# A change to a kernel

A Trainium2 kernel in raw Bass. Each change is traced through the code before it is run; then its result is given, and at the end why.

## The inputs

From the reference program:

~~~python
kernel_name = 'mk_adaln_d1_jaxref_r4_1ace7e'
~~~

The reference program's inputs, by name, type and shape:

~~~text
L0_attn_hidden_states: float32 [4, 512, 1024]
L0_attn_in_proj_w: float32 [1024, 4096]
L0_attn_conv_w: float32 [2048, 4]
L0_attn_conv_b: float32 [2048]
L0_attn_x_proj_w: float32 [96, 2048]
L0_attn_dt_proj_w: float32 [2048, 64]
L0_attn_dt_bias: float32 [2048]
L0_attn_A_log: float32 [2048, 16]
L0_attn_D_param: float32 [2048]
L0_attn_out_proj_w: float32 [1024, 2048]
L0_attn_dt_ln_w: float32 [64]
L0_attn_B_ln_w: float32 [16]
L0_attn_C_ln_w: float32 [16]
L0_ffn_W_res: float32 [16, 1024]
L0_ffn_W_pre: float32 [4, 1024]
L0_ffn_W_post: float32 [4, 1024]
L0_ffn_H_res_base: float32 [4, 4]
L0_ffn_H_pre_base: float32 [4]
L0_ffn_H_post_base: float32 [4]
L0_ffn_gate: float32 [1]
L0_ffn_W_branch: float32 [256, 256]
L0_c: float32 [4, 1024]
L0_wmod: float32 [1024, 6144]
~~~

## The kernel

This version passes the check below. Parts that the changes do not touch are left out, as marked.

~~~python
from contextlib import ExitStack
import concourse.bass as bass
from concourse import mybir
F32 = mybir.dt.float32
ALU = mybir.AluOpType
ACT = mybir.ActivationFunctionType
AX = mybir.AxisListType.X
P = 128
B, T, H = 4, 512, 1024
DIN, N, K, R = 2048, 16, 4, 64
TT = T // P
KH = H // P
KD = DIN // P
NT = B * TT
E = R + 2 * N
S, C = 4, 256
NL = S * S + 2 * S
NG = KD // 4
ITERS, REFRESH = 50, 16
TAU = 0.1
EPS_LN, EPS_RMS, EPS_FFN = 1e-5, 1e-6, 1.1920929e-07
G_MIN = 0.25
STEP = 4
VR = 4
HR = 8
F_TAP, F_BIAS, F_C, F_W = 16, 20, 21, 25
LENT = (1, 3)
LEND_AT, ADD_AT = (15, 6), (2, 10)
OWN_SUMS = 4 * NG - len(LENT)
CR_V, CR_SCAN, CR_TH, CR_STT, CR_PROJ = 32, 8, 8, 4, 4
class Steps:
    def __init__(self, eng, sem):
        self.eng, self.sem, self.base, self.n, self.outer = eng, sem, 0, 0, []
    def mark(self, ins):
        ins.then_inc(self.sem, 1)
        self.n += 1
    def done(self):
        return self.base + self.n
    def link(self, ins):
        self.mark(ins)
        self.eng.wait_ge(self.sem, self.done())
    def enter(self, turn, per):
        start = self.done()
        self.outer.append((start, self.base))
        self.base, self.n = start + turn * per, 0
        self.top = self.base
    def leave(self, turns, per):
        start, _ = self.outer.pop()
        self.base, self.n = start + turns * per, 0
def build(nc, x, ident, w_in, conv_w, conv_b, x_proj, dt_proj, dt_bias, A_log, D_param, w_out,
          dt_ln, B_ln, C_ln, W_res, W_pre, W_post, res_base, pre_base, post_base, gate, W_branch,
          c_cols, w_mod, out):
    z_s = nc.dram_tensor("z_s", (B, KD, P, T), F32).ap()
    xc_s = nc.dram_tensor("xc_s", (B, KD, P, T), F32).ap()
    b_s = nc.dram_tensor("b_s", (B, N, T), F32).ap()
    mod_s = nc.dram_tensor("mod_s", (B, 6 * H), F32).ap()
    x1_s = nc.dram_tensor("x1_s", (B, TT, P, H), F32).ap()
    with ExitStack() as ctx:
        def sb(name, shape):
            return ctx.enter_context(nc.sbuf_tensor(name, shape, F32))
        def sem(name):
            return ctx.enter_context(nc.semaphore(name))
# ... lines 63 to 76 left out
        idn = sb("idn", [P, P])
        cols = sb("cols", [P, N + 1, F_W])
        kcur = sb("kcur", [P, 2, F_W])
        alog = sb("alog", [P, N, KD])
        cw = sb("cw", [P, KD, K])
        cb = sb("cb", [P, KD])
        dsc = sb("dsc", [P, KD])
        xpw = sb("xpw", [P, KD, E])
        dpw = sb("dpw", [R + 1, DIN])
        dtln = sb("dtln", [R, 1])
        blnw = sb("blnw", [P, 2 * N])
        wcat = sb("wcat", [P, KH, NL])
        base = sb("base", [P, NL])
        gcol = sb("gcol", [P, 4])
        wbr = sb("wbr", [P, C // P, C])
        ccol = sb("ccol", [P, KH, B])
        modc = sb("modc", [P, B, 2 * KH])
        mcur = sb("mcur", [P, 2 * KH])
        mv = sb("mv", [P, TT, 2])
        st = sb("st", [P, TT, 2, 6])
        sm = sb("sm", [P, NT, 4])
        mv2 = sb("mv2", [P, TT, 2])
        mv2all = sb("mv2all", [P, NT, 2])
        st2 = sb("st2", [P, TT, 2, 6])
        Lall = sb("Lall", [P, NT, NL + 1])
        ms = sb("ms", [P, TT, 4, 3])
        dtr = sb("dtr", [R + 1, T])
        ps = [ctx.enter_context(nc.psum_tensor(f"bank{i}", [P, T], F32)) for i in range(8)]
        names = """phase passed const_in modw0 modw1 modw2 modw3 mod_mm mod_tr mod_ev mod_rows mod_st silu_c modc_ready
            x_in0 x_in1 x_in2 x_in3 var_ready rstd_ready a_ready g_ready
            xn_done nt_done ne_done mc_ready
            w_in0 w_in1 w_in2 w_in3 proj_done tap_done conv_done thx_done xc_done thz_done z_done
            xc_st0 xc_st1 z_st0 z_st1 kcur_ready b_in0 b_in1 v_ready da_ready scan_done th_done stt_done lent_out lent_sum y_zero
            g_in0 g_in1 g_in2 g_in3 gt_done gate_done wo_in0 wo_in1 wo_in2 wo_in3 wo_done out_done row_in rows_in
            x1_done x1_st0 x1_st1 x1_st2 x1_st3 res_in half_done f_var f_rstd f_mul f_add f_sq f_tr f_ev f_mm f_lt f_lg f_lv
# ... lines 112 to 115 left out
        def slots(prefix, n):
            return [s[f"{prefix}{i}"] for i in range(n)]
        def barrier(eng, k):
            alone(eng, k)
            eng.drain().then_inc(s["phase"], 1)
            eng.wait_ge(s["phase"], 5 * (k + 1))
            alone(eng, k)
        def alone(eng, k=None):
            if not isinstance(k, int):
                eng.sem_inc(s["passed"], 1)
        def ph(b, i):
            return b * 2 + (3 + i)
        TAIL = 3 + 2 * B
        def lent(front, g, tt):
            return front and g in LENT and tt == TT - 1
        def sums_before(b, n, g, tt, front):
            if front:
                return (b * N + n) * OWN_SUMS + (g * 4 - sum(l < g for l in LENT) + tt)
            return (B - 1) * N * OWN_SUMS + n * (4 * NG) + g * 4 + tt
        x4 = hring[:].rearrange("p (q j) t -> p q (j t)", q=TT)
# ... lines 136 to 144 left out
        modr = u_sb[0:B].rearrange("p k t -> p (k t)")[:, 0:2 * H]
# ... lines 146 to 158 left out
        def gated(kt, tt):
            return y_sb[:, tt, kt * P:(kt + 1) * P]
        MOD_ORDER = [0, 1, 2, 3, 4, 5, 10, 11, 6, 7, 8, 9]
        MOD_SLOT = [0, 1, 2, 0, 2, 3, 0, 1, 2, 3, 2, 3]
        mod_slots = [dt_sb[:, 0:8], dt_sb[:, 8:16]] + [
            y_sb[:, 2 * r:2 * r + 2].rearrange("p a (b t) -> p (a b) t", t=T) for r in range(2)]
        MOD_EARLY = 4
        def mod_w(m):
            return mod_slots[MOD_SLOT[m]]
        def mod_load(m):
            return MOD_SLOT[:m + 1].count(MOD_SLOT[m])
        def mod_before(m):
            return max((i for i in range(m) if MOD_SLOT[i] == MOD_SLOT[m]), default=None)
        def mod_row(b, j):
            return mod_s[bass.ds(b, 1), j * H:(j + 1) * H].rearrange("o h -> (o h)").partition_broadcast(P)
        mixb = dt_sb[:, 0:8].rearrange("p (a b) t -> p a (b t)", a=TT)
        def skv(i, n):
            return dt_sb[:, i, 0:n]
# ... lines 177 to 185 left out
        TILES = [(b, tt) for b in (2, 3, 0, 1) for tt in range(TT)]
# ... lines 187 to 194 left out
        def _(sp):
            sp.sem_inc(s["xc_st0"], 16)
            sp.sem_inc(s["xc_st1"], 16)
            sp.sem_inc(s["z_st0"], 16)
            sp.sem_inc(s["z_st1"], 16)
            for tt in range(TT):
                sp.sem_inc(s[f"x1_st{tt}"], 32)
            consts = [(idn[:], ident), (ccol[:], c_cols), (alog[:], A_log), (cw[:], conv_w), (cb[:], conv_b),
                      (dsc[:], D_param), (xpw[:], x_proj), (dpw[0:R, :], dt_proj), (dpw[R:R + 1, :], dt_bias),
                      (dtln[:], dt_ln), (blnw[:, 0:N], B_ln.partition_broadcast(P)),
                      (blnw[:, N:2 * N], C_ln.partition_broadcast(P)),
                      (wcat[:, :, 0:S * S], W_res), (wcat[:, :, S * S:S * S + S], W_pre),
                      (wcat[:, :, S * S + S:NL], W_post),
                      (base[:, 0:S * S], res_base.partition_broadcast(P)),
                      (base[:, S * S:S * S + S], pre_base.partition_broadcast(P)),
                      (base[:, S * S + S:NL], post_base.partition_broadcast(P)),
                      (gcol[:, 0:1], gate.partition_broadcast(P)), (wbr[:], W_branch)]
            for dst, src in consts:
                sp.dma_start(dst, src).then_inc(s["const_in"], 16)
            modw = slots("modw", 4)
            def load_mod(m):
                if mod_before(m) is not None:
                    sp.wait_ge(s["mod_mm"], mod_before(m) + 1)
                sp.dma_start(mod_w(m), w_mod[MOD_ORDER[m]]).then_inc(modw[MOD_SLOT[m]], 16)
            x_in = slots("x_in", 4)
            def load_x(b):
                for tt in range(TT):
                    sp.dma_start(x4[:, tt, :], x[bass.ds(b, 1), tt].rearrange("o p h -> (o p) h")
                                 ).then_inc(x_in[tt], 16)
            w_slot = slots("w_in", 4)
# ... lines 225 to 227 left out
            def load_gate(b, kt):
                sp.wait_ge(s["gate_done"], b * KD + (kt + 1))
                for slot, src in ((gx[kt % 4], xc_s), (gz[kt % 4], z_s)):
                    sp.dma_start(slot, src[bass.ds(b, 1), kt].rearrange("o p t -> (o p) t")).then_inc(g_in[kt % 4], 16)
            b_in = slots("b_in", 2)
            def dram3(t, b, n):
                return t[bass.ds(b, 1), bass.ds(n, 1)].rearrange("o q p t -> (o q p) t")
            def load_w(b, i, par):
                f = b * N + i * 2 + par
                sp.wait_ge(s["proj_done"], f * 2 + 1)
                sp.dma_start(wring[:, 2 * par], w_in[bass.ds(i * 2 + par, 1)].rearrange("o p k c -> (o p) k c")
                             ).then_inc(w_slot[2 * par], 16)
                sp.wait_ge(s["proj_done"], f * 2 + 2)
                sp.dma_start(wring[:, 2 * par + 1], w_in[bass.ds(i * 2 + (KD + par), 1)].rearrange("o p k c -> (o p) k c")
                             ).then_inc(w_slot[2 * par + 1], 16)
            def store_front(b, i, par):
                f = b * N + i * 2 + par
                sp.wait_ge(s["xc_done"], f + 3)
                sp.dma_start(dram3(xc_s, b, i * 2 + par), xcb[:, par]).then_inc(xc_st[par], 16)
                sp.wait_ge(s["z_done"], f + 2)
                sp.dma_start(dram3(z_s, b, i * 2 + par), szb[:, par]).then_inc(z_st[par], 16)
            def load_b(b, i, par):
                n = b * N + i * 2 + par
                sp.wait_ge(s["v_ready"], n * KD + KD)
                sp.dma_start(bbc[:, par], b_s[bass.ds(b, 1), bass.ds(i * 2 + par, 1)]
                             .rearrange("o n t -> (o n t)").partition_broadcast(P)).then_inc(b_in[par], 16)
            def stores_end(b):
                for par in range(2):
                    sp.wait_ge(xc_st[par], b * (8 * 16) + 9 * 16)
                    sp.wait_ge(z_st[par], b * (8 * 16) + 9 * 16)
            def scan(b, front, k):
                def step(i, first):
                    for par in range(2):
                        if front:
                            load_w(b + 1, i, par)
                        if not first:
                            load_b(b, i, par)
                        if front and not first:
                            store_front(b + 1, i - 1, par)
# ... lines 267 to 280 left out
            def middle(b, k, gate=True, delta=True, ln=True):
                def load_wo(t):
                    sp.wait_ge(s["wo_done"], b * KD + (t + 1))
                    sp.dma_start(wring[:, t % 4].rearrange("p k c -> p (k c)"), w_out[t]
                                 ).then_inc(wo_in[t % 4], 16)
                def half_rows(t, tt, half):
                    return t[bass.ds(b, 1), tt].rearrange("o p h -> (o p) h")[:, 512 * half:512 * half + 512]
                def load_residual(half):
                    for tt in range(TT):
                        if half:
                            sp.wait_ge(x1_st[tt], b * 32 + 48)
                        sp.dma_start(xres[:, tt, :], half_rows(x, tt, half)).then_inc(s["res_in"], 16)
                def store_x1(half):
                    for tt in range(TT):
                        sp.wait_ge(s["x1_done"], b * 8 + (4 * half + tt + 1))
                        sp.dma_start(half_rows(x1_s, tt, half), xres[:, tt, :]).then_inc(x1_st[tt], 16)
                def load_u(q):
                    sp.dma_start(u_sb[:, 4 * q:4 * q + 4, :],
                                 xc_s[bass.ds(b + 1, 1), 4 * q:4 * q + 4].rearrange("o k p t -> (o p) k t")
                                 ).then_inc(u_in[q], 16)
# ... lines 301 to 321 left out
                if delta:
                    sp.wait_ge(s["n_ev"], b * 2 + 4)
                    sp.dma_start(b_s[bass.ds(b + 1, 1)].rearrange("o n t -> (o n) t"), bT).then_inc(s["bs_st"], 16)
                    sp.wait_ge(s["bs_st"], b * 16 + 32)
                if gate:
# ... lines 327 to 331 left out
                if not gate:
                    load_mod(10)
                    load_mod(11)
                    sp.wait_ge(s["mod_ev"], 12)
                    sp.wait_ge(s["mod_rows"], 2)
                    sp.dma_start(mod_s[:, 2 * H:6 * H], modg).then_inc(s["mod_st"], 16)
                    sp.wait_ge(s["mod_st"], 16)
                if delta:
                    load_b(b + 1, 0, 0)
                    load_b(b + 1, 0, 1)
                barrier(sp, k)
            load_x(0)
            for m in range(MOD_EARLY):
                load_mod(m)
            def front_step(i, first):
                for par in range(2):
                    load_w(0, i, par)
                    if not first:
                        store_front(0, i - 1, par)
            front_step(0, True)
            barrier(sp, 0)
            for m, (lo, hi) in enumerate(((1, 2), (2, 4), (4, 6), (6, N // 2))):
                load_mod(MOD_EARLY + m)
                with sp.Fori(lo, hi) as i:
                    front_step(i, False)
            for par in range(2):
                store_front(0, N // 2 - 1, par)
            stores_end(0)
            barrier(sp, 1)
            middle(-1, 2, gate=False)
            with sp.Fori(0, B - 2) as b:
                scan(b, True, ph(b, 0))
                middle(b, ph(b, 1))
            scan(B - 2, True, ph(B - 2, 0))
            middle(B - 2, ph(B - 2, 1), ln=False)
# ... lines 367 to 380 left out
            barrier(sp, TAIL)
            sp.sem_inc(s["phase"], 1)
            t3_in, t3_st = slots("t3_in", 2), slots("t3_st", 2)
            for k, (b, tt) in enumerate(TILES):
# ... lines 385 to 392 left out
                sp.wait_ge(s["t3_mix"], k + 5)
                sp.dma_start(out[b, tt], x1[r][:, tt, :]).then_inc(t3_st[r], 16)
            for r in range(2):
                sp.wait_ge(t3_st[r], 2 * 16 * TT)
        @block.tensor
        def _(pe):
            pe.wait_ge(s["const_in"], 16 * 20)
            for name, credit in (("proj_done", CR_PROJ), ("th_done", CR_TH), ("wo_done", 4)):
                pe.sem_inc(s[name], credit)
            pe.wait_ge(s["silu_c"], 1)
            modw = slots("modw", 4)
            def mod_turn(m):
                pe.wait_ge(modw[MOD_SLOT[m]], 16 * mod_load(m))
                if m >= 2:
                    pe.wait_ge(s["mod_ev"], m - 1)
                for k in range(KH):
                    mm = pe.matmul(ps[4 + m % 2][0:B, :], ccol[:, k, :], mod_w(m)[:, k, :], start=(k == 0), stop=(k == KH - 1))
                mm.then_inc(s["mod_mm"], 1)
            for m in range(MOD_EARLY):
                mod_turn(m)
            pe.wait_ge(s["mod_ev"], 4)
            for j in range(2 * KH):
                mm = pe.transpose(ps[2][:, j * B:(j + 1) * B], modr[:, j * P:(j + 1) * P], idn[0:B, 0:B])
            mm.then_inc(s["mod_tr"], 1)
            def turn_ln(b, h, bank, ring):
                pe.wait_ge(s["ne_done"], b * KH + (h + 5 - ring))
                for tt in range(TT):
                    if h == 0:
                        pe.wait_ge(s["xn_done"], b * TT + (tt + 1))
                    mm = pe.transpose(ps[bank][:, tt * P:(tt + 1) * P], x4[:, tt, h * P:(h + 1) * P], idn[:])
                mm.then_inc(s["nt_done"], 1)
            w_slot = slots("w_in", 4)
            def project(b, i, par, which, k0, k1):
                f = b * N + i * 2 + par
                if k0 == 0:
                    pe.wait_ge(w_slot[2 * par + which], b * (8 * 16) + i * 16 + 16)
                    pe.wait_ge(s["z_done" if which else "conv_done"], f + 1)
                for k in range(k0, k1):
                    mm = pe.matmul(ps[6 + which][:], wring[:, 2 * par + which, k, :], hT[:, k, :],
                                   start=(k == 0), stop=(k == KH - 1))
                if k1 == KH:
                    mm.then_inc(s["proj_done"], 1)
# ... lines 435 to 459 left out
            def middle(b, k, gate=True, delta=True, ln=True):
                def turn(kt):
                    pe.wait_ge(s["gate_done"], b * KD + (kt + 3))
                    for tt in range(TT):
                        mm = pe.transpose(ps[4 + kt % 2][:, tt * P:(tt + 1) * P], y_sb[:, tt, kt * P:(kt + 1) * P], idn[:])
                    mm.then_inc(s["gt_done"], 1)
# ... lines 466 to 479 left out
                def turn_norms():
                    pe.wait_ge(s["bt_ready"], b + 2)
                    alone(pe)
                    for tt in range(TT):
                        mm = pe.transpose(ps[6][0:R, tt * P:(tt + 1) * P], sA[:, tt, 0:R], idn[:])
                    for tt in range(TT):
                        mm = pe.transpose(ps[7][0:N, tt * P:(tt + 1) * P], sA[:, tt, R:R + N], idn[:])
                    mm.then_inc(s["n_tr"], 1)
                def dt_product(kt):
                    if kt == 0:
                        pe.wait_ge(s["n_ev"], b * 2 + 4)
                    if kt < 4 and gate:
                        pe.wait_ge(s["half_done"], b * TT + (kt + 1))
                    pe.wait_ge(s["dt_done"], b * KD + (KD + kt + 1))
                    pe.matmul(ps[kt % 4][:], dpw[:, kt * P:(kt + 1) * P], dtr[:], start=True, stop=True
                              ).then_inc(s["dt_mm"], 1)
# ... lines 496 to 515 left out
                if delta:
                    pe.wait_ge(s["xp_ev"], b + 2)
                    if ln:
                        pe.wait_ge(s["ne_done"], b * KH + (3 * KH + 4))
                    for tt in range(TT):
                        mm = pe.transpose(ps[7][:, tt * E:(tt + 1) * E], ssmT[:, tt * P:(tt + 1) * P], idn[0:E, 0:E])
# ... lines 522 to 544 left out
                    mod_turn(7)
                    for kt in range(KD):
                        dt_product(kt)
                        if kt in (2, 5, 8, 11):
                            mod_turn(8 + kt // 3)
                barrier(pe, k)
            for h in range(KH):
                turn_ln(0, h, h % 4, 4)
            barrier(pe, 0)
            with pe.Fori(0, N // 2) as i:
                for par in range(2):
                    for which in range(2):
                        project(0, i, par, which, 0, KH)
# ... lines 558 to 566 left out
            def logits(b):
                r = b % 2
                pe.wait_ge(s["f_ev"], 8 * (b + 1))
                for h in range(KH):
                    mm = pe.matmul(ps[4 + r][0:NL, :], wcat[:, h, :], h2T[r][:, h, :], start=(h == 0), stop=(h == KH - 1))
                mm.then_inc(s["f_mm"], 1)
            def logits_back(b):
                pe.wait_ge(s["f_lt"], b + 1)
                if b >= 2:
                    pe.wait_ge(s["f_lv"], b - 1)
                for tt in range(TT):
                    mm = pe.transpose(ps[6 + b % 2][:, tt * NL:(tt + 1) * NL], lgT[b % 2][:, tt * P:(tt + 1) * P], idn[0:NL, 0:NL])
                mm.then_inc(s["f_lg"], 1)
            for b in range(B):
                for tt in range(TT):
                    n = b * TT + tt
                    pe.wait_ge(s["f_add"], n + 1)
                    for h in range(KH):
                        bank = (tt % 2) * 2 + h // 4
                        if h % 4 == 0 and n >= 2:
                            pe.wait_ge(s["f_ev"], (n - 2) * 2 + (h // 4 + 1))
                        mm = pe.transpose(ps[bank][:, (h % 4) * P:(h % 4 + 1) * P], h2[b][:, tt, h * P:(h + 1) * P], idn[:])
                        if h % 4 == 3:
                            mm.then_inc(s["f_tr"], 1)
# ... lines 591 to 596 left out
            for k, (b, tt) in enumerate(TILES):
                pe.wait_ge(s["t3_pre"], k + 1)
                for j in range(2):
                    mm = pe.transpose(ps[tt % 2][:, j * P:(j + 1) * P], pre[:, tt, j * P:(j + 1) * P], idn[:])
                mm.then_inc(s["t3_tr"], 1)
                pe.wait_ge(s["t3_ev"], k + 1)
                for j in range(2):
                    mm = pe.matmul(ps[2 + tt % 2][:, 0:C], thx[:, (tt % 2) * C + j * P:(tt % 2) * C + (j + 1) * P],
                                   wbr[:, j, :], start=(j == 0), stop=(j == 1))
                mm.then_inc(s["t3_y"], 1)
        @block.scalar
        def _(act):
            own = Steps(act, s["act_own"])
            act.sem_inc(s["ne_done"], 4)
            act.sem_inc(s["lent_out"], 1)
            act.wait_ge(s["const_in"], 16 * 20)
            cth = sm[:].rearrange("p a b -> p (a b)")[:, 0:KH * B]
            act.activation(cth, ccol[:].rearrange("p k b -> p (k b)"), ACT.Tanh, scale=0.5).then_inc(s["a_ready"], 1)
            act.activation(alog[:], alog[:], ACT.Exp).then_inc(s["a_ready"], 1)
            act.activation(gcol[:, 1:2], gcol[:, 0:1], ACT.Exp, scale=-1.0).then_inc(s["a_ready"], 1)
            def evict_mod(m):
                act.wait_ge(s["mod_mm"], m + 1)
                c = MOD_ORDER[m]
                dst = modr[:, c * T:(c + 1) * T] if c < 4 else modg[:, (c - 4) * T:(c - 3) * T]
                act.activation(dst, ps[4 + m % 2][0:B, :], ACT.Identity, bias=1.0 if c in (8, 9) else 0.0, scale=0.5
                               ).then_inc(s["mod_ev"], 1)
            for m in range(MOD_EARLY):
                evict_mod(m)
            act.preload_act_table_set("natural_log_exp_and_others")
            def ln_rstd(b):
                act.wait_ge(s["var_ready"], b + 1)
                own.link(act.activation(sm[:, 0:TT, 1], sm[:, 0:TT, 0], ACT.Ln))
                act.activation(sm[:, 0:TT, 1], sm[:, 0:TT, 1], ACT.Exp, scale=-0.5).then_inc(s["rstd_ready"], 1)
            ln_rstd(0)
            def evict_ln(b, h, bank):
                if h == 0:
                    act.wait_ge(s["mc_ready"], b + 1)
                act.wait_ge(s["nt_done"], b * KH + (h + 1))
                act.activation(hT[:, h, :], ps[bank][:], ACT.Identity, bias=mcur[:, h:h + 1],
                               scale=mcur[:, KH + h:KH + h + 1]).then_inc(s["ne_done"], 1)
            def first_tap(b, i, par):
                f = b * N + i * 2 + par
                act.wait_ge(s["proj_done"], f * 2 + (CR_PROJ + 1))
                act.wait_ge(s["xc_done"], f + 1)
                act.activation(acc[:, par, :], ps[6][:], ACT.Identity, bias=kcur[:, par, F_BIAS:F_BIAS + 1],
                               scale=kcur[:, par, F_TAP + K - 1:F_TAP + K]).then_inc(s["tap_done"], 1)
            def tanh_x(b, i, par):
                f = b * N + i * 2 + par
                act.wait_ge(s["conv_done"], f + 2)
                act.wait_ge(s["xc_done"], f + 2)
                act.activation(thx[:], acc[:, par, :], ACT.Tanh).then_inc(s["thx_done"], 1)
            def tanh_z(b, i, par):
                f = b * N + i * 2 + par
                act.wait_ge(s["proj_done"], f * 2 + (CR_PROJ + 2))
                act.wait_ge(s["z_done"], f + 1)
                act.activation(thz[:], ps[7][:], ACT.Tanh, scale=0.5).then_inc(s["thz_done"], 1)
            def scan(b, front, k):
                def lend(i, par, g):
                    n = b * N + i * 2 + par
                    act.wait_ge(s["th_done"], (n * NG + g) * 4 + (CR_TH + TT))
                    act.wait_ge(s["lent_sum"], n * 2 + (1 + g // 2))
                    act.activation(lent_sb[:, g // 2, :], ps[TT - 1][:], ACT.Copy,
                                   scale=kcur[:, par, F_C + TT - 1:F_C + TT]).then_inc(s["lent_out"], 1)
                def step(i, first):
                    for par in range(2):
                        pi, pp = (i, 0) if par else (i - 1, 1)
# ... lines 663 to 686 left out
            def middle(b, k, gate=True, delta=True, ln=True):
                act.preload_act_table_set("natural_log_exp_and_others")
                if not gate:
                    evict_mod(4)
                    evict_mod(5)
                if ln:
                    ln_rstd(b + 2)
                    for h in range(KH):
                        evict_ln(b + 2, h, 7)
                if delta:
                    act.wait_ge(s["xp_done"], b + 2)
                    act.activation(ssmT, ps[6][0:E, :], ACT.Copy).then_inc(s["xp_ev"], 1)
                if delta:
                    act.wait_ge(s["rms_sq"], b + 2)
                    own.link(act.activation(ms[:, :, 1, :], ms[:, :, 0, :], ACT.Ln))
                    act.activation(ms[:, :, 1, :], ms[:, :, 1, :], ACT.Exp, scale=-0.5).then_inc(s["rms_rs"], 1)
                    if not gate:
                        evict_mod(6)
                    act.wait_ge(s["n_tr"], b + 2)
                    act.activation(dtr[0:R, :], ps[6][0:R, :], ACT.Copy, scale=dtln[:]).then_inc(s["n_ev"], 1)
                    act.activation(bT, ps[7][0:N, :], ACT.Copy).then_inc(s["n_ev"], 1)
                    if not gate:
                        evict_mod(7)
                    for kt in range(KD):
                        if not gate and kt in (4, 7, 10, 13):
                            evict_mod(7 + kt // 3)
                        act.wait_ge(s["dt_mm"], b * KD + (KD + kt + 1))
                        act.wait_ge(s["dt_done"], b * KD + (KD + kt + 2))
                        e = e3[kt % 3]
                        own.link(act.activation(e, ps[kt % 4][:], ACT.Abs))
                        own.link(act.activation(e, e, ACT.Exp, scale=-1.0))
                        act.activation(l3[kt % 3], e, ACT.Ln, bias=1.0).then_inc(s["e_done"], 1)
                barrier(act, k)
# ... lines 720 to 744 left out
            def logits_out(b):
                act.wait_ge(s["f_mm"], b + 1)
                if b >= 2:
                    act.wait_ge(s["f_lg"], b - 1)
                act.activation(lgT[b % 2], ps[4 + b % 2][0:NL, :], ACT.Copy).then_inc(s["f_lt"], 1)
# ... lines 750 to 777 left out
            def first_terms(k):
                b, tt = TILES[k]
                if k >= 4:
                    act.wait_ge(s["t3_mix"], k + 1)
                h = h2[b][:, tt, 0:C]
                Hw = Hall[:, b * TT + tt, :]
                act.activation(pre[:, tt, :], h, ACT.Copy, scale=Hw[:, 16:17])
                for j in range(S):
                    ins = act.activation(mixb[:, tt, j * C:(j + 1) * C], h, ACT.Copy, scale=Hw[:, 4 * j:4 * j + 1])
                ins.then_inc(s["t3_first"], 1)
# ... lines 788 to 796 left out
        def _(pool):
# ... lines 798 to 802 left out
            def scan(b, front, k):
                b_in = slots("b_in", 2)
                def y_lent(g):
                    return y_sb[:, TT - 1, g * 512:(g + 1) * 512]
                def add_lent(i, par, g):
                    pool.wait_ge(s["lent_out"], (b * N + i * 2 + par) * 2 + (2 + g // 2))
                    pool.tensor_tensor(y_lent(g), y_lent(g), lent_sb[:, g // 2, :], ALU.add).then_inc(s["lent_sum"], 1)
                def step(i, first):
                    for par in range(2):
                        pool.wait_ge(b_in[par], b * (8 * 16) + i * 16 + 16)
                        for kt in range(KD):
                            g = (b * N + i * 2 + par) * KD + kt
                            pool.wait_ge(s["scan_done"], g + (CR_SCAN - VR + 1))
                            if first and par == 0 and kt < TT:
                                pool.wait_ge(s[f"x1_st{kt}"], b * 32 + 32)
                            pool.tensor_tensor(vring[:, kt % VR, :], u_sb[:, kt, :], bbc[:, par, :], ALU.mult
                                               ).then_inc(s["v_ready"], 1)
                            if front and kt in ADD_AT and not (first and par == 0):
                                add_lent(*((i, 0) if par else (i - 1, 1)), LENT[ADD_AT.index(kt)])
# ... lines 822 to 833 left out
            def middle(b, k, delta=True):
                if delta:
                    for kt in range(KD):
                        pool.wait_ge(s["nw_done"], b * KD + (KD + kt + 1))
                        pool.tensor_tensor(c3[kt % 3], e3[kt % 3], c3[kt % 3], ALU.subtract).then_inc(s["q_done"], 1)
                barrier(pool, k)
# ... lines 840 to 864 left out
        def _(dve):
            own = Steps(dve, s["dve_own"])
            for name, credit in (("scan_done", CR_SCAN), ("stt_done", CR_STT), ("conv_done", 1), ("z_done", 1),
                                 ("xc_done", 2), ("gate_done", 4), ("dt_done", 4)):
                dve.sem_inc(s[name], credit)
            def ts(out_, in_, a, b_, op0, op1=None):
                return dve.tensor_scalar(out_, in_, a, b_, op0, op1) if op1 is not None else dve.tensor_scalar(out_, in_, a, None, op0)
            def newton(r, v, t):
                own.link(dve.tensor_tensor(t, r, r, ALU.mult))
                own.link(dve.tensor_tensor(t, t, v, ALU.mult))
                own.link(ts(t, t, -0.5, 1.5, ALU.mult, ALU.add))
                own.link(dve.tensor_tensor(r, r, t, ALU.mult))
            own.mark(dve.memset(cols[:], 0.0))
            dve.memset(dtr[R:R + 1, :], 1.0)
            dve.wait_ge(s["const_in"], 16 * 20)
            dve.wait_ge(s["dve_own"], own.done())
            ts(cols[:, 0:N, F_TAP:F_TAP + K], cw[:], 0.5, None, ALU.mult)
            ts(cols[:, 0:N, F_BIAS], cb[:], 0.5, None, ALU.mult)
            dve.wait_ge(s["a_ready"], 2)
            ts(cols[:, 0:N, 0:KD], alog[:], -1.0, None, ALU.mult)
            cth = sm[:].rearrange("p a b -> p (a b)")[:, 0:KH * B]
            ccf = ccol[:].rearrange("p k b -> p (k b)")
            dve.scalar_tensor_tensor(ccf, cth, 1.0, ccf, ALU.add, ALU.mult).then_inc(s["silu_c"], 1)
            dve.wait_ge(s["a_ready"], 3)
            own.link(ts(gcol[:, 1:2], gcol[:, 1:2], 1.0, None, ALU.add))
            own.link(dve.reciprocal(gcol[:, 2:3], gcol[:, 1:2]))
            own.link(ts(gcol[:, 3:4], gcol[:, 2:3], -1.0, 1.0, ALU.mult, ALU.add))
            def norm_stats(b):
                ts(mcur[:], modc[:, bass.ds(b, 1), :].rearrange("p o j -> p (o j)"), 1.0, None, ALU.mult
                   ).then_inc(s["mc_ready"], 1)
                for tt in range(TT):
                    dve.wait_ge(s[f"x_in{tt}"], b * 16 + 16)
                    for half in range(2):
                        ins = dve.bn_stats(st[:, tt, half, :], x4[:, tt, 512 * half:512 * half + 512])
                own.link(ins)
                alone(dve)
                for tt in range(TT):
                    ins = dve.bn_aggr(mv[:, tt, :], st[:, tt].rearrange("p a b -> p (a b)"))
                own.link(ins)
                ts(sm[:, 0:TT, 0], mv[:, :, 1], EPS_LN, None, ALU.add).then_inc(s["var_ready"], 1)
            def norm_apply(b):
                dve.wait_ge(s["rstd_ready"], b + 1)
                newton(sm[:, 0:TT, 1], sm[:, 0:TT, 0], sm[:, 0:TT, 2])
                for tt in range(TT):
                    ts(x4[:, tt, :], x4[:, tt, :], mv[:, tt, 0:1], sm[:, tt, 1:2], ALU.subtract, ALU.mult
                       ).then_inc(s["xn_done"], 1)
            dve.wait_ge(s["mod_tr"], 1)
            pv = ps[2][:, 0:2 * KH * B].rearrange("p (j b) -> p b j", b=B)
            dve.tensor_copy(modc[:, :, 0:KH], pv[:, :, 0:KH])
            own.link(ts(modc[:, :, KH:2 * KH], pv[:, :, KH:2 * KH], 1.0, None, ALU.add))
            dve.wait_ge(s["silu_c"], 1)
            norm_stats(0)
            norm_apply(0)
            barrier(dve, 0)
            def columns(n, par):
                ts(kcur[:, par, :], cols[:, bass.ds(n, 1), :].rearrange("p o j -> p (o j)"), 1.0, None, ALU.mult
                   ).then_inc(s["kcur_ready"], 1)
            def tap(b, i, par, q):
                f = b * N + i * 2 + par
                if q == 1:
                    dve.wait_ge(s["tap_done"], f + 1)
                else:
                    dve.wait_ge(s["dve_own"], own.done())
                ins = dve.scalar_tensor_tensor(acc[:, par, q:T], ps[6][:, 0:T - q], kcur[:, par, F_TAP + K - 1 - q:F_TAP + K - q],
                                               acc[:, par, q:T], ALU.mult, ALU.add)
                if q == K - 1:
                    ins.then_inc(s["conv_done"], 1)
                else:
                    own.mark(ins)
            def finish_x(b, i, par):
                f = b * N + i * 2 + par
                dve.wait_ge(s["thx_done"], f + 1)
                dve.wait_ge(s[f"xc_st{par}"], b * (8 * 16) + i * 16 + 16)
                dve.scalar_tensor_tensor(xcb[:, par, :], thx[:], 1.0, acc[:, par, :], ALU.add, ALU.mult
                                         ).then_inc(s["xc_done"], 1)
            def finish_z(b, i, par):
                f = b * N + i * 2 + par
                dve.wait_ge(s["thz_done"], f + 1)
                dve.wait_ge(s[f"z_st{par}"], b * (8 * 16) + i * 16 + 16)
                dve.scalar_tensor_tensor(szb[:, par, :], thz[:], 1.0, ps[7][:], ALU.add, ALU.mult
                                         ).then_inc(s["z_done"], 1)
            def scan(b, front, k):
                def over_states(b, i, par, g, tt, zeroth):
                    grp = (b * N + i * 2 + par) * NG + g
                    dve.wait_ge(s["th_done"], grp * 4 + (CR_TH + tt + 1))
                    yv = y_sb[:, tt, g * 512:(g + 1) * 512]
                    ccol_ = kcur[:, par, F_C + tt:F_C + tt + 1]
                    if zeroth:
                        ins = ts(yv, ps[tt][:], ccol_, None, ALU.mult)
                    else:
                        ins = dve.scalar_tensor_tensor(yv, ps[tt][:], ccol_, yv, ALU.mult, ALU.add)
                    ins.then_inc(s["stt_done"], 1)
                def step(i, first):
                    for par in range(2):
                        pi, pp = (i, 0) if par else (i - 1, 1)
# ... lines 960 to 1002 left out
            def middle(b, k, gate=True, delta=True, ln=True):
                def evict(half, tt):
                    dve.wait_ge(s["out_done"], b * 8 + (4 * half + tt + 1))
                    if tt == 0:
                        dve.wait_ge(s["res_in"], b * 128 + 64 * (half + 1))
                    if tt == 0 and half == 0:
                        dve.wait_ge(s["row_in"], b * 16 + 16)
                        if ln:
                            dve.wait_ge(s["nt_done"], b * KH + 3 * KH)
                    ins = dve.tensor_tensor(prod[:, tt % 2, :], ps[4 * half + tt][:], row[:, 512 * half:512 * half + 512], ALU.mult)
                    if half == 0:
                        ins.then_inc(s["half_done"], 1)
                        dve.wait_ge(s["half_done"], b * TT + (tt + 1))
                    else:
                        own.link(ins)
                    own.link(dve.tensor_tensor(xres[:, tt, :], prod[:, tt % 2, :], xres[:, tt, :], ALU.add))
                    dve.bn_stats(st2[:, tt, half, :], xres[:, tt, :]).then_inc(s["x1_done"], 1)
                    if half:
                        dve.wait_ge(s["x1_done"], b * 8 + (4 + tt + 1))
                        alone(dve)
                        ins = dve.bn_aggr(mv2[:, tt, :], st2[:, tt].rearrange("p a b -> p (a b)"))
                    if half and tt == TT - 1:
                        own.link(ins)
                        ts(mv2all[:].rearrange("p (b q) l -> p b (q l)", b=B)[:, bass.ds(b, 1), :].rearrange("p o j -> p (o j)"),
                           mv2[:].rearrange("p q l -> p (q l)"), 1.0, None, ALU.mult)
                for kt in range(KD):
                    if gate:
                        dve.wait_ge(s["gt_done"], b * KD + (kt + 1))
                        dve.wait_ge(s[f"g_in{kt % 4}"], b * (4 * 32) + 32 * (kt // 4 + 1))
                        own.link(dve.scalar_tensor_tensor(acc[:, kt % 2, :], gx[kt % 4], dsc[:, kt:kt + 1],
                                                          ps[4 + kt % 2][:], ALU.mult, ALU.add))
                        dve.scalar_tensor_tensor(y_sb[:, :, kt * P:(kt + 1) * P],
                                                 acc[:, kt % 2, :].rearrange("p (q c) -> p q c", q=TT), 0.5,
                                                 gz[kt % 4].rearrange("p (q c) -> p q c", q=TT), ALU.mult, ALU.mult
                                                 ).then_inc(s["gate_done"], 1)
                    if ln and kt == 6:
                        norm_stats(b + 2)
                    if ln and kt == 7:
                        norm_apply(b + 2)
                if not gate:
                    finish_mod(2, 6)
                if delta:
                    norms(b + 1)
                if gate:
                    for tt in range(TT):
                        evict(0, tt)
                after = {10: 0, 13: 1, 15: 2} if gate and delta else {}
                if delta:
                    softplus(b + 1, not gate, lambda kt: kt in after and evict(1, after[kt]))
                if gate:
                    for tt in range(len(after), TT):
                        evict(1, tt)
                barrier(dve, k)
            def norms(b):
# ... lines 1057 to 1059 left out
                for j, (lo, hi) in enumerate(((0, R), (R, R + N), (R + N, E))):
                    own.link(dve.tensor_reduce(ms[:, :, 0, j], sq[:, :, lo:hi], AX, ALU.add))
                    ins = ts(ms[:, :, 0, j], ms[:, :, 0, j], 1.0 / (hi - lo), EPS_RMS, ALU.mult, ALU.add)
                ins.then_inc(s["rms_sq"], 1)
                dve.wait_ge(s["rms_rs"], b + 1)
# ... lines 1065 to 1073 left out
            def finish_mod(j, turns):
                dve.wait_ge(s["mod_ev"], turns)
                g = modg[:, (j - 2) * H:(j - 1) * H]
                t0, t1 = acc[0:B].rearrange("p a t -> p (a t)"), row[0:B, :]
                own.link(ts(t0, g, -1.0, None, ALU.mult))
                own.link(dve.tensor_tensor(t0, t0, g, ALU.max))
                own.link(ts(t0, t0, G_MIN, None, ALU.max))
                own.link(ts(t1, g, 0.0, 2.0, ALU.is_ge, ALU.mult))
                dve.scalar_tensor_tensor(g, t1, -1.0, t0, ALU.add, ALU.mult).then_inc(s["mod_rows"], 1)
                dve.wait_ge(s["mod_rows"], 1 if j == 2 else 2)
            def softplus(b, mod, between):
                def rounded(kt):
                    dve.wait_ge(s["e_done"], b * KD + (kt + 1))
                    ts(c3[kt % 3], e3[kt % 3], 1.0, -1.0, ALU.add, ALU.add).then_inc(s["nw_done"], 1)
                    own.mark(dve.scalar_tensor_tensor(dt_sb[:, kt, :], ps[kt % 4][:], 0.0, l3[kt % 3], ALU.max, ALU.add))
                rounded(0)
# ... lines 1090 to 1121 left out
            middle(B - 1, ph(B - 1, 1), delta=False, ln=False)
            ts(sm[:, :, 0], mv2all[:, :, 1], EPS_LN, None, ALU.add).then_inc(s["f_var"], 1)
            dve.wait_ge(s["f_rstd"], 1)
            newton(sm[:, :, 1], sm[:, :, 0], sm[:, :, 2])
            own.link(dve.tensor_copy(mv2all[:, :, 1], sm[:, :, 1]))
            def logits(b):
                dve.wait_ge(s["f_lg"], b + 1)
                dve.tensor_copy(Lall[:, b * TT:(b + 1) * TT, 0:NL],
                                ps[6 + b % 2][:, 0:TT * NL].rearrange("p (q l) -> p q l", q=TT)).then_inc(s["f_lv"], 1)
# ... lines 1131 to 1142 left out
            def ask(ins):
                asked[0] += 1
                ins.then_inc(s["ask"], 1)
                dve.wait_ge(s["answer"], asked[0])
            def v4(t):
                return t.rearrange("p (q i j) -> p q i j", q=NT, i=S)
            def v4t(t):
                return t.rearrange("p (q i j) -> p q j i", q=NT, i=S)
            def v3(t):
                return t.rearrange("p (q i) -> p q i", q=NT)
            def row_b(t):
                return t.rearrange("p (q i o) -> p q i o", q=NT, o=1).to_broadcast([P, NT, S, S])
            def flat(t):
                return t.rearrange("p (r j) -> p r j", j=S)
            def over_j(t):
                return t.rearrange("p (r o) -> p r o", o=1).to_broadcast([P, NT * S, S])
            def over_i(t, i):
                return t.rearrange("p (q j) -> p q j", q=NT)
            def tt_i(dst, a, v, op):
                return dve.tensor_tensor(v4(dst), v4(a), v.rearrange("p (q o j) -> p q o j", q=NT, o=1)
                                         .to_broadcast([P, NT, S, S]), op)
            def tt_j(dst, a, u, op):
                return dve.tensor_tensor(flat(dst), flat(a), over_j(u), op)
            def red_j(dst, a, op):
                return dve.tensor_reduce(dst.rearrange("p (r o) -> p r o", o=1), flat(a), AX, op)
            def red_i(dst, a, op):
                return dve.tensor_reduce(v3(dst), v4t(a), AX, op)
            dve.wait_ge(s["f_lv"], B)
# ... lines 1171 to 1175 left out
            PL = Lall[:, :, S * S:NL].rearrange("p q (g j) -> p q g j", g=2)
# ... lines 1177 to 1198 left out
            def balance(last):
                own.link(tt_i(Tb, Kb, vb, ALU.mult))
                own.link(red_j(Sb_, Tb, ALU.add))
                own.link(dve.reciprocal(ub, Sb_))
                own.link(tt_j(Tb, Kb, ub, ALU.mult))
                own.link(red_i(Sb_, Tb, ALU.add))
                last(dve.reciprocal(vb, Sb_))
# ... lines 1206 to 1239 left out
            def combine(k, summed):
                b, tt = TILES[k]
                dve.wait_ge(s["dve_own"], summed)
                dve.wait_ge(s["t3_y"], k + 1)
                for n in range(S):
                    mo = mixb[:, tt, n * C:(n + 1) * C]
                    ins = dve.scalar_tensor_tensor(mo, ps[2 + tt % 2][:, 0:C], Hall[:, b * TT + tt, 20 + n:21 + n], mo, ALU.mult, ALU.add)
                ins.then_inc(s["t3_sum"], 1)
# ... lines 1248 to 1253 left out
def kernel(**inputs):
# ... lines 1255 to 1258 left out
    def cols(w, k):
        return w.reshape(k, P, *w.shape[1:]).swapaxes(0, 1)
# ... lines 1261 to 1290 left out
    for name, v in arrays.items():
        v = np.ascontiguousarray(v)
        maps[f"in_{name}"] = v
        args[name] = nc.dram_tensor(f"in_{name}", v.shape, mybir.dt.from_np(v.dtype), kind="ExternalInput").ap()
    out = nc.dram_tensor("out_y", (B, TT, P, H), F32, kind="ExternalOutput").ap()
# ... lines 1296 to 1299 left out
~~~

## The check

Each version is built for the chip and then run in the instruction-level simulator with its race detector on. The run must end, and the outputs must be finite and agree with the reference within bounds. A version can fail by a data race, a semaphore race, a deadlock, NaN or inf, wrong values, a read of memory that it has not written, or a refusal by the build. The simulator fills memory that was never written with NaN and refuses most reads of bytes that still belong to an earlier tile.

## Change 1, to the kernel above

~~~diff
--- before.py
+++ after.py
@@ -102,7 +102,7 @@
         ms = sb("ms", [P, TT, 4, 3])
         dtr = sb("dtr", [R + 1, T])
         ps = [ctx.enter_context(nc.psum_tensor(f"bank{i}", [P, T], F32)) for i in range(8)]
-        names = """phase passed const_in modw0 modw1 modw2 modw3 mod_mm mod_tr mod_ev mod_rows mod_st silu_c modc_ready
+        names = """phase passed const_in later_in modw0 modw1 modw2 modw3 mod_mm mod_tr mod_ev mod_rows mod_st silu_c modc_ready
             x_in0 x_in1 x_in2 x_in3 var_ready rstd_ready a_ready g_ready
             xn_done nt_done ne_done mc_ready
             w_in0 w_in1 w_in2 w_in3 proj_done tap_done conv_done thx_done xc_done thz_done z_done
@@ -199,8 +199,9 @@
             sp.sem_inc(s["z_st1"], 16)
             for tt in range(TT):
                 sp.sem_inc(s[f"x1_st{tt}"], 32)
-            consts = [(idn[:], ident), (ccol[:], c_cols), (alog[:], A_log), (cw[:], conv_w), (cb[:], conv_b),
-                      (dsc[:], D_param), (xpw[:], x_proj), (dpw[0:R, :], dt_proj), (dpw[R:R + 1, :], dt_bias),
+            first = [(ccol[:], c_cols), (idn[:], ident), (alog[:], A_log), (cw[:], conv_w), (cb[:], conv_b),
+                     (gcol[:, 0:1], gate.partition_broadcast(P))]
+            later = [(dsc[:], D_param), (xpw[:], x_proj), (dpw[0:R, :], dt_proj), (dpw[R:R + 1, :], dt_bias),
                       (dtln[:], dt_ln), (blnw[:, 0:N], B_ln.partition_broadcast(P)),
                       (blnw[:, N:2 * N], C_ln.partition_broadcast(P)),
                       (wcat[:, :, 0:S * S], W_res), (wcat[:, :, S * S:S * S + S], W_pre),
@@ -208,8 +209,8 @@
                       (base[:, 0:S * S], res_base.partition_broadcast(P)),
                       (base[:, S * S:S * S + S], pre_base.partition_broadcast(P)),
                       (base[:, S * S + S:NL], post_base.partition_broadcast(P)),
-                      (gcol[:, 0:1], gate.partition_broadcast(P)), (wbr[:], W_branch)]
-            for dst, src in consts:
+                      (wbr[:], W_branch)]
+            for dst, src in first:
                 sp.dma_start(dst, src).then_inc(s["const_in"], 16)
             modw = slots("modw", 4)
             def load_mod(m):
@@ -340,9 +341,12 @@
                     load_b(b + 1, 0, 0)
                     load_b(b + 1, 0, 1)
                 barrier(sp, k)
-            load_x(0)
             for m in range(MOD_EARLY):
                 load_mod(m)
+                if m == 0:
+                    load_x(0)
+            for dst, src in later:
+                sp.dma_start(dst, src).then_inc(s["later_in"], 16)
             def front_step(i, first):
                 for par in range(2):
                     load_w(0, i, par)
@@ -357,6 +361,7 @@
             for par in range(2):
                 store_front(0, N // 2 - 1, par)
             stores_end(0)
+            sp.wait_ge(s["later_in"], 16 * len(later))
             barrier(sp, 1)
             middle(-1, 2, gate=False)
             with sp.Fori(0, B - 2) as b:
@@ -396,11 +401,18 @@
                 sp.wait_ge(t3_st[r], 2 * 16 * TT)
         @block.tensor
         def _(pe):
-            pe.wait_ge(s["const_in"], 16 * 20)
+            pe.wait_ge(s["const_in"], 16 * 6)
             for name, credit in (("proj_done", CR_PROJ), ("th_done", CR_TH), ("wo_done", 4)):
                 pe.sem_inc(s[name], credit)
             pe.wait_ge(s["silu_c"], 1)
             modw = slots("modw", 4)
+            def turn_ln(b, h, bank, ring):
+                pe.wait_ge(s["ne_done"], b * KH + (h + 5 - ring))
+                for tt in range(TT):
+                    if h == 0:
+                        pe.wait_ge(s["xn_done"], b * TT + (tt + 1))
+                    mm = pe.transpose(ps[bank][:, tt * P:(tt + 1) * P], x4[:, tt, h * P:(h + 1) * P], idn[:])
+                mm.then_inc(s["nt_done"], 1)
             def mod_turn(m):
                 pe.wait_ge(modw[MOD_SLOT[m]], 16 * mod_load(m))
                 if m >= 2:
@@ -409,18 +421,14 @@
                     mm = pe.matmul(ps[4 + m % 2][0:B, :], ccol[:, k, :], mod_w(m)[:, k, :], start=(k == 0), stop=(k == KH - 1))
                 mm.then_inc(s["mod_mm"], 1)
             for m in range(MOD_EARLY):
+                if m == MOD_EARLY - 1:
+                    for h in range(4):
+                        turn_ln(0, h, h, 4)
                 mod_turn(m)
             pe.wait_ge(s["mod_ev"], 4)
             for j in range(2 * KH):
-                mm = pe.transpose(ps[2][:, j * B:(j + 1) * B], modr[:, j * P:(j + 1) * P], idn[0:B, 0:B])
+                mm = pe.transpose(ps[6][:, j * B:(j + 1) * B], modr[:, j * P:(j + 1) * P], idn[0:B, 0:B])
             mm.then_inc(s["mod_tr"], 1)
-            def turn_ln(b, h, bank, ring):
-                pe.wait_ge(s["ne_done"], b * KH + (h + 5 - ring))
-                for tt in range(TT):
-                    if h == 0:
-                        pe.wait_ge(s["xn_done"], b * TT + (tt + 1))
-                    mm = pe.transpose(ps[bank][:, tt * P:(tt + 1) * P], x4[:, tt, h * P:(h + 1) * P], idn[:])
-                mm.then_inc(s["nt_done"], 1)
             w_slot = slots("w_in", 4)
             def project(b, i, par, which, k0, k1):
                 f = b * N + i * 2 + par
@@ -548,7 +556,7 @@
                         if kt in (2, 5, 8, 11):
                             mod_turn(8 + kt // 3)
                 barrier(pe, k)
-            for h in range(KH):
+            for h in range(4, KH):
                 turn_ln(0, h, h % 4, 4)
             barrier(pe, 0)
             with pe.Fori(0, N // 2) as i:
@@ -609,7 +617,7 @@
             own = Steps(act, s["act_own"])
             act.sem_inc(s["ne_done"], 4)
             act.sem_inc(s["lent_out"], 1)
-            act.wait_ge(s["const_in"], 16 * 20)
+            act.wait_ge(s["const_in"], 16 * 6)
             cth = sm[:].rearrange("p a b -> p (a b)")[:, 0:KH * B]
             act.activation(cth, ccol[:].rearrange("p k b -> p (k b)"), ACT.Tanh, scale=0.5).then_inc(s["a_ready"], 1)
             act.activation(alog[:], alog[:], ACT.Exp).then_inc(s["a_ready"], 1)
@@ -620,14 +628,15 @@
                 dst = modr[:, c * T:(c + 1) * T] if c < 4 else modg[:, (c - 4) * T:(c - 3) * T]
                 act.activation(dst, ps[4 + m % 2][0:B, :], ACT.Identity, bias=1.0 if c in (8, 9) else 0.0, scale=0.5
                                ).then_inc(s["mod_ev"], 1)
-            for m in range(MOD_EARLY):
-                evict_mod(m)
-            act.preload_act_table_set("natural_log_exp_and_others")
             def ln_rstd(b):
                 act.wait_ge(s["var_ready"], b + 1)
                 own.link(act.activation(sm[:, 0:TT, 1], sm[:, 0:TT, 0], ACT.Ln))
                 act.activation(sm[:, 0:TT, 1], sm[:, 0:TT, 1], ACT.Exp, scale=-0.5).then_inc(s["rstd_ready"], 1)
+            for m in range(MOD_EARLY - 1):
+                evict_mod(m)
+            act.preload_act_table_set("natural_log_exp_and_others")
             ln_rstd(0)
+            evict_mod(MOD_EARLY - 1)
             def evict_ln(b, h, bank):
                 if h == 0:
                     act.wait_ge(s["mc_ready"], b + 1)
@@ -876,7 +885,7 @@
                 own.link(dve.tensor_tensor(r, r, t, ALU.mult))
             own.mark(dve.memset(cols[:], 0.0))
             dve.memset(dtr[R:R + 1, :], 1.0)
-            dve.wait_ge(s["const_in"], 16 * 20)
+            dve.wait_ge(s["const_in"], 16 * 6)
             dve.wait_ge(s["dve_own"], own.done())
             ts(cols[:, 0:N, F_TAP:F_TAP + K], cw[:], 0.5, None, ALU.mult)
             ts(cols[:, 0:N, F_BIAS], cb[:], 0.5, None, ALU.mult)
@@ -890,8 +899,6 @@
             own.link(dve.reciprocal(gcol[:, 2:3], gcol[:, 1:2]))
             own.link(ts(gcol[:, 3:4], gcol[:, 2:3], -1.0, 1.0, ALU.mult, ALU.add))
             def norm_stats(b):
-                ts(mcur[:], modc[:, bass.ds(b, 1), :].rearrange("p o j -> p (o j)"), 1.0, None, ALU.mult
-                   ).then_inc(s["mc_ready"], 1)
                 for tt in range(TT):
                     dve.wait_ge(s[f"x_in{tt}"], b * 16 + 16)
                     for half in range(2):
@@ -902,19 +909,23 @@
                     ins = dve.bn_aggr(mv[:, tt, :], st[:, tt].rearrange("p a b -> p (a b)"))
                 own.link(ins)
                 ts(sm[:, 0:TT, 0], mv[:, :, 1], EPS_LN, None, ALU.add).then_inc(s["var_ready"], 1)
+            def mod_columns(b):
+                ts(mcur[:], modc[:, bass.ds(b, 1), :].rearrange("p o j -> p (o j)"), 1.0, None, ALU.mult
+                   ).then_inc(s["mc_ready"], 1)
             def norm_apply(b):
                 dve.wait_ge(s["rstd_ready"], b + 1)
                 newton(sm[:, 0:TT, 1], sm[:, 0:TT, 0], sm[:, 0:TT, 2])
                 for tt in range(TT):
                     ts(x4[:, tt, :], x4[:, tt, :], mv[:, tt, 0:1], sm[:, tt, 1:2], ALU.subtract, ALU.mult
                        ).then_inc(s["xn_done"], 1)
-            dve.wait_ge(s["mod_tr"], 1)
-            pv = ps[2][:, 0:2 * KH * B].rearrange("p (j b) -> p b j", b=B)
-            dve.tensor_copy(modc[:, :, 0:KH], pv[:, :, 0:KH])
-            own.link(ts(modc[:, :, KH:2 * KH], pv[:, :, KH:2 * KH], 1.0, None, ALU.add))
             dve.wait_ge(s["silu_c"], 1)
             norm_stats(0)
             norm_apply(0)
+            dve.wait_ge(s["mod_tr"], 1)
+            pv = ps[6][:, 0:2 * KH * B].rearrange("p (j b) -> p b j", b=B)
+            dve.tensor_copy(modc[:, :, 0:KH], pv[:, :, 0:KH])
+            own.link(ts(modc[:, :, KH:2 * KH], pv[:, :, KH:2 * KH], 1.0, None, ALU.add))
+            mod_columns(0)
             barrier(dve, 0)
             def columns(n, par):
                 ts(kcur[:, par, :], cols[:, bass.ds(n, 1), :].rearrange("p o j -> p (o j)"), 1.0, None, ALU.mult
@@ -1036,6 +1047,7 @@
                                                  gz[kt % 4].rearrange("p (q c) -> p q c", q=TT), ALU.mult, ALU.mult
                                                  ).then_inc(s["gate_done"], 1)
                     if ln and kt == 6:
+                        mod_columns(b + 2)
                         norm_stats(b + 2)
                     if ln and kt == 7:
                         norm_apply(b + 2)
~~~

### Trace

1. Hunks in order.
 - `names`: new semaphore `later_in`.
 - SP constants: `consts` splits into `first` (ccol, idn, alog, cw, cb, gcol[:, 0:1]) on `const_in`, and `later` (the rest).
 - SP issue order: `load_mod(0)`, `load_x(0)`, `load_mod(1..3)`, then `later` on `later_in`.
 - SP: `wait_ge(later_in, 16 * len(later))` before `barrier(sp, 1)`.
 - PE, ACT, DVE: the `const_in` wait falls from 320 to 96.
 - PE: `turn_ln` moves up; heads 0..3 run before `mod_turn(3)` into banks 0..3; the modulation transposes go to `ps[6]` instead of `ps[2]`; the later loop covers heads 4..7.
 - ACT: `evict_mod(3)` moves behind the table preload and `ln_rstd(0)`.
 - DVE: the `mcur` write leaves `norm_stats` for `mod_columns`; the `mod_tr` wait and `modc` copies move behind `norm_apply(0)`; `middle` calls `mod_columns(b + 2)` before `norm_stats(b + 2)`.

2. Counts of constants. `first` has 6 entries, so the final value of `const_in` is 96, which is what each printed wait asks. `later` has dsc, xpw, dpw twice, dtln, blnw twice, wcat three times, base three times and wbr: 14. The old list had 20, so nothing is lost or doubled. The Trainium skill's DMA page warns that an intermediate count on a shared semaphore does not say which transfer has landed. Both waits ask the full total (96 and 224), so all the data has landed when they pass.

3. Who reads a `first` constant early? DVE reads cw and cb for `cols`, alog after `a_ready` 2, ccol with `cth`, and gcol after `a_ready` 3. ACT reads ccol, alog and gcol[:, 0:1]. PE reads ccol and idn. All six are in `first`, including the gate that moved out of the tail of the old list.

4. Can a `later` constant be read before the SP wait? SP issues `barrier(sp, 1)` only after `later_in` is 224, and each engine leaves barrier 1 only when `phase` is 10, which includes SP's increment. Printed uses: `dsc` under `gate` in `middle`, `dpw` in `dt_product`, `dtln` in ACT's `middle`, `wcat` in `logits`, `wbr` in the last tile loop. `middle(-1, 2, gate=False)` follows barrier 1. The front phase uses wring, hT and kcur; kcur comes from `cols`, whose columns here are A (0..15), taps 16..19, bias 20, and a C part left zero by the memset. None depends on `later`. `dve.memset(dtr[R:R + 1, :], 1.0)` touches dtr, not dpw. The xpw and blnw readers (lines 496-515, 1065-1073) are inside `middle` and `norms`, past barrier 1. Lines 558-566 and 720-744 are left out and are not guessed at. Closed.

5. Does Pool wait on `const_in`? Lines 798-802 are left out; the printed Pool code has no such wait. No finding rests on it.

6. Deadlock through the new interleaving. Hand run.
 - SP: constants, `load_mod(0)` into slot 0, x tiles, `load_mod(1)`, `load_mod(2)`. `load_mod(3)`: MOD_SLOT[3] is 0, `mod_before` is 0, so it waits for `mod_mm` 1.
 - DVE reaches `silu_c` after `a_ready` 2, with no modulation result needed.
 - PE: `mod_turn(0)` and `(1)` into banks 4 and 5; `mod_turn(2)` waits for `mod_ev` 1.
 - ACT: `evict_mod(0..2)` need `mod_mm` 1, 2, 3. Then `ln_rstd(0)` waits for `var_ready` 1.
 - DVE: `norm_stats(0)` needs only `x_in`, issued before `load_mod(1)`; it gives `var_ready`.
 - ACT gives `rstd_ready`; DVE `norm_apply(0)` gives `xn_done` 1..4.
 - PE `turn_ln(0, h, h, 4)`: `ne_done` thresholds 1, 2, 3, 4 are met by the credit of 4; `xn_done` 1..4 at h = 0. `nt_done` becomes 4.
 - PE `mod_turn(3)`: modw0 must be 32 (two loads, `mod_load(3)` = 2), `mod_ev` 2 is present. Bank 5.
 - ACT `evict_mod(3)` needs `mod_mm` 4, then `mod_ev` is 4.
 - PE transposes, `mod_tr` 1; DVE copies and `mod_columns(0)` raises `mc_ready`.
 - ACT `evict_ln(0, 0)` needs `mc_ready` 1 and `nt_done` 1; PE head 4 needs `ne_done` 5.
 Every wait has an earlier producer, so the chain ends. The old place of `mod_tr` before `norm_stats` would have closed a cycle here; the move took it away.

7. PSUM banks. Is bank 2 in use twice? Head 2 now fills `ps[2]` before the modulation transposes, so the old target would have been overwritten; the new target is `ps[6]`, and DVE's `pv` names the same bank. Before barrier 0 nothing else printed writes `ps[6]`. Its next writer is `project` with which = 0, after PE's barrier 0, and DVE reads `pv` before its own barrier 0, where the drain increments `phase`. Heads 4..7 reuse banks 0..3 only after `ne_done` 5..8, that is after ACT's eviction of that very bank. Banks 4 and 5: `mod_turn(3)` into 5 follows `evict_mod(1)` through `mod_ev` 2. The engines never meet in a bank without a semaphore between them.

8. Shared bytes of `sm`. `cth` covers sm[:, 0:8, :], written by ACT and read by DVE. `norm_stats(0)` writes sm[:, 0:4, 0] earlier in time than before. The wait `dve.wait_ge(s["silu_c"], 1)` still stands ahead of it, and `silu_c` is raised by the only reader of `cth`. ACT's write of sm[:, 0:4, 1] follows `var_ready`. Clean.

9. Other buffers now live together: x4 is `hring`, modr is u_sb[0:B], and the modulation slots are in dt_sb and y_sb. x was already loaded into x4 during the modulation in the old order; only the normalisation in place now overlaps, and PE reads x4 after `xn_done`. modr is complete at `mod_ev` 4 before PE transposes it.

10. DVE's modc and mcur. The second `modc` write is linked (`own.link`), and then `mod_columns(0)` reads modc. The first, a `tensor_copy`, precedes the linked one on the same engine. The Trainium skill calls VectorE's queue strict FIFO and says that after every DVE op the next does not start until the pipe empties, which puts the copy before the linked op; the link then supplies the semaphore that the page requires for a read after write. `own.n` counts in emission order, so the moved links only shift the numbers.

11. `middle`. The order at kt = 6 is `mod_columns(b + 2)` then `norm_stats(b + 2)`: the same instruction sequence as the old body. `mc_ready` still rises once per batch: 1 for batch 0, 2 in `middle(-1)`, and so on, matching `b + 1` in `evict_ln`. mcur is overwritten for batch 1 only past barrier 1, after batch 0's evictions. No caller that loses its mcur write is printed.

12. ACT tables: `evict_mod(3)` runs Identity after the natural-log set is preloaded. The Trainium skill says that cheap functions such as identity appear in every set, so the values hold.

13. Weighing. No certain fault and no schedule-dependent one follows. The riskiest new access is the write of the modulation transposes into `ps[6]` while normalised heads sit in banks 0..3; the matching `pv = ps[6]` and barrier 0 before `project` close it. The delayed constants are closed by the `later_in` wait ahead of barrier 1. The forecast is a pass, with the left-out Pool and front-phase lines as the remaining doubt.

Verdict before the run: it passes the check (chance of passing: 90 in 100).

### Result

The version passed the check.

## Why change 1 passed

A near version deadlocked:

~~~text
DeadlockException: Deadlock detected!
simulate(): machine quiescent with 52 timeline(s) still parked — deadlock:
  core 0 I-1479: parked on SemWait { wait: SyncWait { sync_type: semaphore, id: 123, ant_name: Some("xn_done"), wait_mode: sem_ge_imm, wait_value: Some(1), wait_reg: None }, receive_overhead_ns: 29 }
  core 0 I-4278: parked on SemWait 
~~~

From that version to this one:

~~~diff
--- before.py
+++ after.py
@@ -422,5 +422,5 @@
                 mm.then_inc(s["mod_mm"], 1)
             for m in range(MOD_EARLY):
-                if m == 3:
+                if m == MOD_EARLY - 1:
                     for h in range(4):
                         turn_ln(0, h, h, 4)
@@ -629,12 +629,13 @@
                 act.activation(dst, ps[4 + m % 2][0:B, :], ACT.Identity, bias=1.0 if c in (8, 9) else 0.0, scale=0.5
                                ).then_inc(s["mod_ev"], 1)
-            for m in range(MOD_EARLY):
-                evict_mod(m)
-            act.preload_act_table_set("natural_log_exp_and_others")
             def ln_rstd(b):
                 act.wait_ge(s["var_ready"], b + 1)
                 own.link(act.activation(sm[:, 0:TT, 1], sm[:, 0:TT, 0], ACT.Ln))
                 act.activation(sm[:, 0:TT, 1], sm[:, 0:TT, 1], ACT.Exp, scale=-0.5).then_inc(s["rstd_ready"], 1)
+            for m in range(MOD_EARLY - 1):
+                evict_mod(m)
+            act.preload_act_table_set("natural_log_exp_and_others")
             ln_rstd(0)
+            evict_mod(MOD_EARLY - 1)
             def evict_ln(b, h, bank):
                 if h == 0:
~~~

The easiest place to break is ACT's order before `evict_ln`. The change puts `turn_ln(0, h, h, 4)` ahead of `mod_turn(3)` on PE. So `mod_mm` 4 now depends on `xn_done` 1, which DVE's `norm_apply(0)` raises after `rstd_ready` 1, which ACT's `ln_rstd(0)` raises. ACT must therefore reach `ln_rstd(0)` without needing `mod_mm` 4. `for m in range(MOD_EARLY - 1)` evicts only 0 to 2, needing `mod_mm` 1 to 3, and `evict_mod(MOD_EARLY - 1)` stands behind `ln_rstd(0)`.

The near version looped over `range(MOD_EARLY)` first. `evict_mod(3)` waited for `mod_mm` 4, PE waited for `xn_done`, DVE waited for `rstd_ready`, and `ln_rstd(0)` sat behind that eviction. The message shows I-1479 parked on `xn_done` with wait value 1. It names no engine, but the wait is likely PE's in `turn_ln`; the rest of the list is cut off.

The same kind of cycle is avoided on DVE, because `dve.wait_ge(s["mod_tr"], 1)` now follows `norm_apply(0)`; no run of the variant with it in front is shown. In the kernel before the change PE ran every early `mod_turn` and the modulation transposes before any `turn_ln`, so the eviction loop could not block.

The deciding rule comes from the code: each engine's printed waits run in order, so their graph across engines must have no cycle. The Trainium skill is not needed for it.

On a chip. No chip run of this version is shown, and a pass in the simulator leaves that open.

The trace in hindsight. The forecast was right. Step 6 decided it: it ran `evict_mod(0..2)`, then `ln_rstd(0)`, then the heads, then `evict_mod(3)`, and its counts recompute. Step 13 placed the main risk in `ps[6]`, whereas the near run shows the ACT order was the fragile line. Step 10 leaned on the pipe drain, which the VectorE page says is not a data-visibility fence; the link and FIFO order carry that step. Steps 4, 5 and 11 rested partly on left-out lines, step 4 by placing the `xpw` and `blnw` readers there. The pass settles those doubts for the simulator only.

To carry over. When work on one engine is moved ahead of a producer that another engine awaits, follow each engine's waits in order around the whole loop, and check that the moved work's own inputs do not sit behind that wait.
